# Feed-forward, linear attention, feed-forward, routed experts, rotary causal attention, routed experts

A Trainium2 kernel in raw Bass, and a series of changes to it. Each change is traced through the code, then its result is given.

The kernel keeps 2048 tokens resident in `x` and runs six residual layers over four chunks of 512 tokens, numbered `L` = 0 to 23. For each `L`, Vector's `norm` takes means and variances, Pool's `rstd` forms the inverse square root, Tensor and Scalar transpose the normalized chunk in `ln`, and Vector splits it into a high and a low part in `uh` and `ul`. Causal attention runs eight steps of twelve blocks: `score_max` works one step ahead to find row maxima, while `score` and Scalar's Exp work on the current step, and Pool's `alone` fills per-head key buffers returned by `kz`. Side work is spread over the blocks by the table `HOOKS`, which each engine reads at its own (s, k). All order between engines, and most order between Pool's own instructions, comes from counting semaphores with explicit `wait_ge` lines.

## The inputs

The reference program's inputs, by name, type and shape:

~~~text
L0_attn_x: float32 [2, 1024, 128]
L0_attn_Wq: float32 [128, 128]
L0_attn_Wk: float32 [128, 128]
L0_attn_Wv: float32 [128, 128]
L0_attn_Wp: float32 [128, 128]
L0_attn_bp: float32 [128]
L0_attn_conv_w: float32 [128, 3]
L0_attn_conv_b: float32 [128]
L0_ffn_ln_gamma: float32 [128]
L0_ffn_ln_beta: float32 [128]
L0_ffn_fc1_q: int32 [128, 512]
L0_ffn_fc1_scales: float32 [1, 512]
L0_ffn_fc1_bias: float32 [512]
L0_ffn_fc2_q: int32 [512, 128]
L0_ffn_fc2_scales: float32 [4, 128]
L0_ffn_fc2_bias: float32 [128]
L1_attn_w_qkv: float32 [128, 384]
L1_attn_w_proj: float32 [128, 128]
L1_ffn_router_w: float32 [16, 128]
L1_ffn_Wg: float32 [16, 128, 64]
L1_ffn_Wu: float32 [16, 128, 64]
L1_ffn_Wd: float32 [16, 64, 128]
L1_ffn_Sg: float32 [128, 256]
L1_ffn_Su: float32 [128, 256]
L1_ffn_Sd: float32 [256, 128]
L1_ffn_shared_gate_w: float32 [128, 1]
~~~

## The kernel

This version passes the check below. Parts that the changes do not touch are left out, as marked.

~~~python
import concourse.bass as bass
from concourse import mybir
from contextlib import ExitStack
F32 = mybir.dt.float32
F32R = mybir.dt.float32r
BF16 = mybir.dt.bfloat16
I32 = mybir.dt.int32
U32 = mybir.dt.uint32
ALU = mybir.AluOpType
ACT = mybir.ActivationFunctionType
AX = mybir.AxisListType
P = 128
D = 128
B, S = 2, 1024
TILES = B * S // P
CT = 4
CW = CT * P
NC = TILES // CT
H, HD = 16, 8
F = 512
FB = F // P
E_, FE, FS = 16, 64, 256
NU = E_ * FE // P + FS // P
NR = E_ + 1
EPS = 1e-5
TB = S // P
G, GH = 4, 4
SL = 32
SCALE = HD ** -0.5
FFN0, LIN, FFN1, MOE0, CAUSAL, MOE1 = range(6)
FFNS = (FFN0, FFN1)
MOES = (MOE0, MOE1)
W_Q, W_KV, W_QKV, W_R, W_END = 0, 128, 384, 768, 786
C_ID, C_MA, C_MB, C_BM, C_HS, C_IO, C_COS, C_SIN, C_SEL = 0, 128, 256, 384, 512, 528, 544, 608, 672
C_END = C_SEL + NU * P
S_S1, S_B1, S_GA, S_BE, S_CW, S_CB, S_END = 0, 4, 8, 9, 10, 13, 14
R_B2, R_BP, R_S2, R_END = 0, 128, 256, 768
B_BLOCKS = [(c, j) for c in range(2) for j in range(4 * c + 4)]
A_BLOCKS = [(3, 0), (2, 0), (1, 0), (0, 0), (4, 0), (5, 0), (6, 0), (7, 0), (7, 1), (6, 1), (5, 1), (4, 1)]
NBLK = len(B_BLOCKS)
STEPS = B * G
def schedule():
    at = {}
    def put(engine, s, k, stage, *args):
        s, k = s + k // NBLK, k % NBLK
        at.setdefault((engine, s, k), []).append((stage, *args))
    for s in range(-1, STEPS + 1):
        if s + 1 < STEPS:
            for half, k in ((0, 4), (1, 12)):
                put("dve", s, k, "negate", s + 1, half)
                put("pe", s, k + 1, "max", s + 1, half)
                put("dve", s, k + 2, "add", s + 1, half)
        if 0 <= s < STEPS:
            for c, k in ((0, 5), (1, 13)):
                last = s == STEPS - 1 and c == 1
                if last:
                    continue
                put("act", s, k, "yraw", s, c)
                put("pe", s, k + 2, "yout", s, c)
                put("dve", s, k + 3, "yout", s, c)
                if s % G == G - 1:
                    put("pe", s, k + 4, "final", s // G, c)
                    put("act", s, k + 4, "final", s // G, c)
                    put("pe", s, k + 5, "project", s // G, c)
                    put("dve", s, k + 6, "update", 4 * CAUSAL + 2 * (s // G) + c)
    for L, k in ((18, 2), (19, 6)):
        for engine in ("pe", "act", "dve"):
            put(engine, -1, k, "ln", L)
    for t in range(TB):
        k = 4 + 2 * t
        for engine in ("pe", "act"):
            if t:
                put(engine, 1, k, "parts", 1, t - 1)
            put(engine, 1, k, "qkv", 1, t)
        for engine in ("dve", "pool"):
            put(engine, 1, k, "rope", 1, t)
    for engine in ("pe", "act"):
        put(engine, 1, k + 2, "parts", 1, TB - 1)
    for s in range(2, STEPS):
        put("pool", s - 2, 7, "alone", s, 0)
        put("pool", s - 2, 11, "alone", s, 1)
    for engine in ("dve", "pool"):
        put(engine, 4, 1, "norm", 20)
        put(engine, 4, 9, "norm", 21)
    for engine in ("pe", "act", "dve"):
        put(engine, 7, 2, "ln", 20)
    return at
HOOKS = schedule()
def macaron(nc, x_in, wa_in, wp_in, gw_in, uw_in, dw_in, q1_in, q2_in, small_in, rows_in, const_in, out):
    ctx = ExitStack()
    with ctx:
        def sb(name, shape, dt=F32):
            return ctx.enter_context(nc.sbuf_tensor(name, shape, dt))
        def sem(name):
            return ctx.enter_context(nc.semaphore(name))
        x = sb("x", [P, TILES, D])
# ... lines 97 to 128 left out
        VX = 2 * TB * H * (HD + 1)
# ... lines 130 to 158 left out
        qta = sb("qta", [P, G + 2, S], F32R)
        kt = sb("kt", [P, G + 2, S], F32R)
        kza = [sb(f"kza{i}", [P, GH, CW], F32R) for i in range(3)]
        qtb = sb("qtb", [P, 2, S], F32R)
# ... lines 163 to 170 left out
        PADS = S + 2
# ... lines 172 to 187 left out
        bank = [ctx.enter_context(nc.psum_tensor(f"bank{i}", [P, CW], F32)) for i in range(8)]
        T, ACC = bank[0], bank[7]
# ... lines 190 to 210 left out
        s_full, kx_ready, o_full, yt_ready, yt_full, mix_ready = (
            sem("s_full"), sem("kx_ready"), sem("o_full"), sem("yt_ready"), sem("yt_full"), sem("mix_ready"))
        qkv_full, qkv_ready, stg_hi, stg_lo, stg_ready, v_ready = (
            sem("qkv_full"), sem("qkv_ready"), sem("stg_hi"), sem("stg_lo"), sem("stg_ready"), sem("v_ready"))
        stg_clear, kz_ready = sem("stg_clear"), sem("kz_ready")
        kt_full, kt_ready = sem("kt_full"), sem("kt_ready")
        a_full, a_free = sem("a_full"), sem("a_free")
# ... lines 218 to 222 left out
        def acc_done(L):
            p, c = divmod(L, 4)
            if p in FFNS:
                return down_done, FB * (L - 4 * p + 1) + (NC * FB if p == FFN1 else 0)
            if p in MOES:
                return down_done, 2 * NC * FB + NU * (c + 1) + (NC * NU if p == MOE1 else 0)
            return acc_ready, c + 1 + (NC if p == CAUSAL else 0)
        def slot(b, g):
            return (g + 2) % G if b == 0 else g + 2
        def kz(s, h, half):
            if s % 2 == 0 and half:
                return (uh, ul)[h // 2][:, h % 2 * CW:(h % 2 + 1) * CW]
            return kza[0 if s % 2 == 0 else 1 + half][:, h, :]
        def tok(c):
            return slice(c * CW, (c + 1) * CW)
        @block.sync
# ... lines 239 to 255 left out
        def _(pool):
            chain = [0]
            def link(ins):
                chain[0] += 1
                ins.then_inc(pch, 1)
                pool.wait_ge(pch, chain[0])
            def rstd(L):
                r = L % 2
                pool.wait_ge(stats_ready, L + 1)
                var = mv[:, r, :, 1]
                r1, r2, r3 = (rs[:, r, n, :] for n in range(3))
                t = rtmp[:, r, :]
                link(pool.tensor_scalar(t, var, EPS, None, ALU.add))
                p = pool.tensor_tensor(r1, t, nhalf[:, :], ALU.pow)
                if L // 4 not in FFNS:
                    p.then_inc(rstd_ready, 1)
                    if L // 4 == LIN:
                        xadd(L, bprow[:, :])
                    return
                link(p)
                link(pool.tensor_tensor(t, r1, r1, ALU.mult))
                link(pool.tensor_tensor(t, t, var, ALU.mult))
                link(pool.tensor_scalar(t, t, EPS, None, ALU.add))
                link(pool.tensor_tensor(r2, t, nhalf[:, :], ALU.pow))
                pool.tensor_tensor(r3, r1, r2, ALU.mult).then_inc(rstd_ready, 1)
                xadd(L, b2q[:, :])
            def xadd(L, row):
# ... lines 283 to 285 left out
                    pool.wait_ge(ub_ready, L % 4 + 1 + (4 if L // 4 == FFN1 else 0))
                xc = x[:, c * CT:(c + 1) * CT, :]
                pool.tensor_tensor(xc, xc, row.unsqueeze(1).to_broadcast([P, CT, D]), ALU.add).then_inc(xadd_ready, 1)
            def tile(b, i):
                n = TB * b + i
                pool.wait_ge(qkv_ready, n + 1)
                pool.tensor_copy(va[:, b, i, :, 0:HD],
                                 qkv[:, n % 2, 2 * D:].rearrange("p (h d) -> p h d", h=H)).then_inc(v_ready, 1)
                pool.wait_ge(stg_hi, n + 1)
                s = stg[:, n % 2, :, :].bitcast(F32)
                pool.tensor_copy(stg[:, n % 2, 0:H, HD:2 * HD], s[:, 0:H, 0:HD])
                pool.tensor_copy(stg[:, n % 2, H:, 2 * HD:3 * HD], s[:, H:, 0:HD]).then_inc(stg_ready, 1)
                pool.wait_ge(stg_ready, n + 1)
            def alone(s, half):
                b, g = divmod(s, G)
                pool.wait_ge(kt_ready, 2 * (TB * b + CT * (half + 1)))
                if s == 0 and half:
                    pool.wait_ge(qkv_full, TB)
                    pool.memset(uh[:, 0:2 * CW].bitcast(F32), 0.0)
                    link(pool.memset(ul[:, 0:2 * CW].bitcast(F32), 0.0))
                if s >= 2:
                    pool.wait_ge(b_full, ((s - 2) * NBLK + (12 if half else 8)) * GH)
                for h in range(GH):
                    r = slice(h * SL, (h + 1) * SL)
                    pool.tensor_copy(kz(s, h, half)[r, :], kt[r, slot(b, g), tok(half)].bitcast(F32))\
                        .then_inc(kz_ready, 1)
                    pool.wait_ge(kz_ready, GH * (2 * s + half) + h + 1)
            pool.memset(nhalf[:, :], -0.5)
            pool.memset(stm[:, :, :, :, :].bitcast(F32), 0.0)
            for z in kza:
                pool.memset(z[:, :, :].bitcast(F32), 0.0)
            pool.wait_ge(c_loaded, 16)
            pool.tensor_copy(identr[:, :], raw_c[:, C_ID:C_ID + P]).then_inc(consts, 1)
            pool.wait_ge(small_loaded, 32)
            pool.tensor_scalar(b2q[:, :], rows[:, R_B2:R_B2 + D], 0.25, None, ALU.mult)
            pool.tensor_copy(bprow[:, :], rows[:, R_BP:R_BP + D]).then_inc(consts, 1)
            rstd(0)
            rstd(1)
            pool.tensor_copy(identb[:, :], raw_c[:, C_ID:C_ID + P])
# ... lines 325 to 333 left out
            def low(part, hi, lo, raw, last=False):
                pool.wait_ge(hi_ready, part)
                pool.tensor_tensor(lo, raw, hi.bitcast(F32), ALU.subtract).then_inc(prep, 1)
# ... lines 337 to 341 left out
            for L in range(4, 20):
                if L == 16:
                    pool.wait_ge(x_ready, 4 * LIN + 4)
                    pool.memset(va[:, :, :, :, HD:HD + 1], 1.0)
                    pool.wait_ge(x_ready, 4 * FFN1 + 4)
                    link(pool.memset(stg[:, :, :, :].bitcast(F32), 0.0))
                    pool.memset(stg[:, :, H:, 3 * HD:3 * HD + 2].bitcast(F32), 1.0).then_inc(stg_clear, 1)
                if L < 18:
                    rstd(L)
            rstd(18)
            for i in range(TB):
                tile(0, i)
                if i == 1:
                    rstd(19)
                if i == CT + 1:
                    alone(0, 0)
            for s, half in ((0, 1), (1, 0), (1, 1)):
                alone(s, half)
            for s in range(-1, STEPS):
                for k in range(NBLK):
                    for todo in HOOKS.get(("pool", s, k), []):
                        if todo[0] == "rope":
                            tile(*todo[1:])
                        if todo[0] == "alone":
                            alone(*todo[1:])
                        if todo[0] == "norm":
                            rstd(todo[1])
                            pool.wait_ge(rstd_ready, todo[1] + 1)
            rstd(22)
            rstd(23)
        @block.scalar
        def _(act):
            chain = [0]
            def link(ins):
                chain[0] += 1
                ins.then_inc(ach, 1)
                act.wait_ge(ach, chain[0])
            act.dma_start(small[:, :], small_in).then_inc(small_loaded, 16)
            act.dma_start(rows, rows_in.to_broadcast([P, R_END])).then_inc(small_loaded, 16)
            act.dma_start(raw_c, const_in).then_inc(c_loaded, 16)
            act.dma_start(raw_a, wa_in).then_inc(a_loaded, 16)
            act.dma_start(wp[:, :, :].rearrange("p a n -> p (a n)"), wp_in).then_inc(a_loaded, 16)
            def ln(L):
                p, c = divmod(L, 4)
                act.wait_ge(ln_t, L + 1)
                if L >= 1:
                    act.wait_ge(split_ready, L)
                dst = ft[:, :]
                if p == LIN:
                    dst = uf[:, c // 2, 1 + (c % 2) * CW:1 + (c % 2 + 1) * CW]
                    act.wait_ge(prep, 3)
# ... lines 393 to 400 left out
            def ffn(p):
                for n in range(NC * FB):
                    k, m = n % FB, n + (16 if p == FFN1 else 0)
                    act.wait_ge(y_full, m + 1)
                    if m >= 4:
                        act.wait_ge(down_done, m - 3)
                    act.activation(hbuf[:, m % 4, :], bank[1 + m % 4][:, :], ACT.Silu,
                                   bias=small[:, S_B1 + k:S_B1 + k + 1],
                                   scale=small[:, S_S1 + k:S_S1 + k + 1]).then_inc(h_ready, 1)
                    if k == 1:
                        ln(4 * p + n // FB + 1)
            def linear(b):
                if b == 1:
                    ln(4 * LIN + 2)
                ln(4 * LIN + 2 * b + 1)
                for c in range(2):
                    n = 2 * b + c
                    act.wait_ge(q_full, n + 1)
                    if n >= 1:
                        act.wait_ge(kv_ready, 4 * b if c == 0 else 0) if b and c == 0 else act.wait_ge(qf_ready, n)
                    link(act.activation(neg[:, 0, :], bank[1 + c][:, :], ACT.Relu, scale=-1.0))
                    act.activation(neg[:, 1, :], neg[:, 0, :], ACT.Exp, scale=-1.0).then_inc(eq_ready, 1)
                for t in range(4):
                    n = 4 * b + t
                    act.wait_ge(kv_full, n + 1)
                    act.wait_ge(qf_ready, 2 * b + 2) if t == 0 else act.wait_ge(kv_ready, n)
                    kp = bank[3 + t % 2][:, :].rearrange("p (t n) -> p t n", t=2)[:, :, 0:D]
                    n0 = neg[:, 0, 0:2 * D].rearrange("p (t n) -> p t n", t=2)
                    n1 = neg[:, 1, 0:2 * D].rearrange("p (t n) -> p t n", t=2)
                    link(act.activation(n0, kp, ACT.Relu, scale=-1.0))
                    act.activation(n1, n0, ACT.Exp, scale=-1.0).then_inc(ek_ready, 1)
            def route(r):
                act.wait_ge(dd_ready, r + 1)
                act.activation(th[:, :, :], dd[:, :, :], ACT.Tanh, scale=0.5).then_inc(th_ready, 1)
            def weights(r):
                act.wait_ge(cw_full, r + 1)
                act.activation(cwt[:, r % 2, :], T[0:3 * NR, 0:CW // 2].bitcast(BF16), ACT.Copy)\
                    .then_inc(cwt_ready, 1)
            def moe(p):
# ... lines 440 to 442 left out
                for n in range(NC * NU):
                    c, u = divmod(n, NU)
                    m = n + (NC * NU if p == MOE1 else 0)
                    act.wait_ge(g_full, m + 1)
# ... lines 447 to 449 left out
                    L = 4 * p + c + 1
                    if u == 1 and L < 24:
                        ln(L)
                    if c < 3 and u == 5:
                        route(r0 + c + 1)
                    if c < 3 and u == 8:
                        weights(r0 + c + 1)
            def qkv_out(b, i):
# ... lines 458 to 464 left out
            def parts(b, i):
                n = TB * b + i
                for which, dst in enumerate((kt, qta)):
                    act.wait_ge(kt_full, 2 * n + which + 1)
                    src = bank[5] if b == 0 and which else T
                    act.activation(dst[:, 2 * b:2 * b + G, i * P:(i + 1) * P],
                                   src[:, :].rearrange("p (g t) -> p g t", g=G), ACT.Copy)\
                        .then_inc(kt_ready, 1)
            def causal():
                ln(17)
                for i in range(TB + 1):
                    if i < TB:
                        qkv_out(0, i)
                    if i >= 1:
                        parts(0, i - 1)
                for s in range(-1, STEPS):
                    for k, (c, j) in enumerate(B_BLOCKS):
                        if s >= 0:
                            blk = s * NBLK + k
                            w = min(CW, CW * (c + 1) - j * P)
                            for h in range(GH):
                                n = blk * GH + h
                                act.wait_ge(b_full, n + 1)
                                if h == 0 and blk >= 2:
                                    act.wait_ge(pv_done, blk - 1)
                                act.activation(pb[:, blk % 2, h, 0:w], bank[1 + n % 3][:, 0:w], ACT.Exp,
                                               scale=SCALE).then_inc(p_ready, 1)
                        for todo in HOOKS.get(("act", s, k), []):
                            if todo[0] == "ln":
                                ln(todo[1])
                            if todo[0] == "qkv":
                                qkv_out(*todo[1:])
                            if todo[0] == "parts":
                                parts(*todo[1:])
                            if todo[0] == "yraw":
                                yraw(*todo[1:])
                            if todo[0] == "final":
                                final(*todo[1:])
                yraw(STEPS - 1, 1)
                final(1, 1)
# ... lines 505 to 527 left out
            ln(8)
            ffn(FFN1)
            moe(MOE0)
            causal()
            moe(MOE1)
        @block.vector
        def _(dve):
            chain = [0]
            def link(ins):
                chain[0] += 1
                ins.then_inc(dch, 1)
                dve.wait_ge(dch, chain[0])
            def norm(L):
                p, c = divmod(L, 4)
                r = L % 2
                if p == 0:
                    dve.wait_ge(x_loaded[c], 16)
                else:
                    dve.wait_ge(x_ready, L - 3)
                for t in range(CT):
                    ins = dve.bn_stats(stats[:, t, :], x[:, c * CT + t, :])
                link(ins)
                for t in range(CT):
                    ins = dve.bn_aggr(mv[:, r, t, :], stats[:, t, :])
                ins.then_inc(stats_ready, 1)
                dve.wait_ge(rstd_ready, L + 1)
                dve.wait_ge(stats_ready, L + 1)
                if L >= 2:
                    dve.wait_ge(ln_t, L - 1)
                for t in range(CT):
                    ins = dve.tensor_scalar(hn[:, r, t, :], x[:, c * CT + t, :], mv[:, r, t, 0:1],
                                            rs[:, r, 2 if p in FFNS else 0, t:t + 1], ALU.subtract, ALU.mult)
                ins.then_inc(norm_ready, 1)
                if p in FFNS:
                    for t in range(CT):
                        ins = dve.tensor_scalar(ub[:, t, :], x[:, c * CT + t, :], mv[:, r, t, 0:1],
                                                rs[:, r, 0, t:t + 1], ALU.subtract, ALU.mult)
                    link(ins)
                    xc = x[:, c * CT:(c + 1) * CT, :]
                    dve.scalar_tensor_tensor(out=xc, in0=ub[:, :, :], scalar=0.5, in1=xc,
                                             op0=ALU.mult, op1=ALU.add).then_inc(ub_ready, 1)
            def split(L):
                p, c = divmod(L, 4)
                dve.wait_ge(ft_ready, L + 1)
                src = ft[:, :]
                if p == LIN:
                    src = uf[:, c // 2, 1 + (c % 2) * CW:1 + (c % 2 + 1) * CW]
                if L in (20, 21):
                    dve.wait_ge(b_full, 7 * NBLK * GH)
                link(dve.tensor_copy(uh[:, tok(c)], src))
                dve.tensor_tensor(ul[:, tok(c)], src, uh[:, tok(c)].bitcast(F32), ALU.subtract)\
                    .then_inc(split_ready, 1)
            def update(L, scale, acc=ACC):
                c = L % 4
                dve.wait_ge(*acc_done(L))
                if L < 12:
                    dve.wait_ge(xadd_ready, L + 1)
                xc = x[:, c * CT:(c + 1) * CT, :]
                dve.scalar_tensor_tensor(out=xc, in0=acc[:, :].rearrange("p (t d) -> p t d", t=CT), scalar=scale,
                                         in1=xc, op0=ALU.mult, op1=ALU.add).then_inc(x_ready, 1)
            def ffn(p):
                for c in range(NC):
                    split(4 * p + c + 1)
                    norm(4 * p + c + 2)
                    update(4 * p + c, 0.25)
            def linear(b):
                if b == 1:
                    split(4 * LIN + 2)
                split(4 * LIN + 2 * b + 1)
                norm(4 * LIN + 2 * b + 2)
                norm(4 * LIN + 2 * b + 3)
                for c in range(2):
                    n = 2 * b + c
                    dve.wait_ge(eq_ready, n + 1)
                    dve.scalar_tensor_tensor(out=qf[:, tok(c)], in0=bank[1 + c][:, :], scalar=0.0, in1=neg[:, 1, :],
                                             op0=ALU.max, op1=ALU.add).then_inc(qf_ready, 1)
                for t in range(4):
                    n = 4 * b + t
                    dve.wait_ge(ek_ready, n + 1)
                    kvp = bank[3 + t % 2][:, :].rearrange("p (t n) -> p t n", t=2)
                    n1 = neg[:, 1, 0:2 * D].rearrange("p (t n) -> p t n", t=2)
                    dve.scalar_tensor_tensor(out=kf[:, 2 * t:2 * t + 2, :], in0=kvp[:, :, 0:D], scalar=0.0, in1=n1,
                                             op0=ALU.max, op1=ALU.add)
# ... lines 611 to 642 left out
            def add_local(b, t):
# ... lines 644 to 648 left out
                if t % 2:
                    update(4 * LIN + 2 * b + t // 2, 1.0)
            def route(r):
                dve.wait_ge(lg_full, r + 1)
                if r >= 1:
                    dve.wait_ge(cs_ready, r)
                lv = T[:, 0:CT * 32].rearrange("p (t n) -> p t n", t=CT)
                dve.tensor_copy(dd[:, 1, :], lv[:, :, E_])
                dve.tensor_copy(lg[:, :, :], lv[:, :, 0:NR + 1]).then_inc(lg_ready, 1)
                dve.wait_ge(lg_ready, r + 1)
                for t in range(CT):
                    ins = dve.max(m8[:, t, :], lg[:, t, 0:E_])
                link(ins)
                for t in range(CT):
                    dve.max_index(ix[:, t, :], m8[:, t, :], lg[:, t, 0:E_])
                dve.tensor_tensor(dd[:, 0, :], m8[:, :, 0], m8[:, :, 1], ALU.subtract).then_inc(dd_ready, 1)
# ... lines 665 to 685 left out
            def moe(p):
# ... lines 687 to 689 left out
                for n in range(NC * NU):
                    c, u = divmod(n, NU)
                    m = n + (NC * NU if p == MOE1 else 0)
                    L = 4 * p + c
                    dve.wait_ge(sg_ready, m + 1)
                    link(dve.tensor_tensor(su[:, m % 2, :], sg[:, m % 2, :], bank[3 + m % 2][:, :], ALU.mult))
                    if m >= 3:
                        dve.wait_ge(down_done, 32 + m - 2)
                    dve.tensor_tensor(hbuf[:, m % 3, :], su[:, m % 2, :], bank[5 + m % 2][:, :], ALU.mult)\
                        .then_inc(hm_ready, 1)
                    if u == 1 and c > 0:
                        update(L - 1, 0.5)
                    if u == 1 and L + 1 < 24:
                        split(L + 1)
                    if u == 2 and L + 2 < 24:
                        norm(L + 2)
                    if c < 3 and u == 4:
                        route(r0 + c + 1)
                    if c < 3 and u == 5:
                        weigh(r0 + c + 1)
                update(4 * p + 3, 0.5)
            def tile(b, i):
                n = TB * b + i
                dve.wait_ge(qkv_ready, n + 1)
                dve.wait_ge(stg_clear, 1)
                if n >= 1:
                    dve.wait_ge(stg_lo, n)
                s = stg[:, n % 2, :, :]
                qk = qkv[:, n % 2, 0:2 * D].rearrange("p (h d) -> p h d", d=HD)
                cos = rope[:, 0, i, :].unsqueeze(1).to_broadcast([P, 2 * H, HD])
                dve.tensor_tensor(ra[:, :, :], qk, cos, ALU.mult)
                hh = HD // 2
                for a in range(2):
                    src = slice((1 - a) * hh, (2 - a) * hh)
                    dst = slice(a * hh, (a + 1) * hh)
                    sin = rope[:, 1, i, dst].unsqueeze(1).to_broadcast([P, 2 * H, hh])
                    ins = dve.tensor_tensor(rb[:, :, dst], qk[:, :, src], sin, ALU.mult)
                link(ins)
                link(dve.tensor_tensor(ra[:, :, :], ra[:, :, :], rb[:, :, :], ALU.add))
                if n >= 2:
                    dve.wait_ge(kt_full, 2 * n - 2)
                dve.tensor_copy(s[:, :, 0:HD], ra[:, :, :]).then_inc(stg_hi, 1)
                dve.wait_ge(stg_hi, n + 1)
                sf = s.bitcast(F32)
                dve.tensor_tensor(s[:, 0:H, 2 * HD:3 * HD], ra[:, 0:H, :], sf[:, 0:H, 0:HD], ALU.subtract)
                dve.tensor_tensor(s[:, H:, HD:2 * HD], ra[:, H:, :], sf[:, H:, 0:HD], ALU.subtract)\
                    .then_inc(stg_lo, 1)
            def negate(s, half):
                n = 2 * s + half
                b, g = divmod(s, G)
                t0 = half * CT
                dve.wait_ge(a_free, s * NBLK * GH + (4 if half == 0 else NBLK) * GH)
# ... lines 742 to 753 left out
            def add_max(s, half):
                n = 2 * s + half
                b, g = divmod(s, G)
                dve.wait_ge(mx_full, n + 1)
                dve.tensor_tensor(qtb[:, s % 2, tok(half)], T[:, :], qta[:, slot(b, g), tok(half)].bitcast(F32), ALU.add)\
                    .then_inc(qtb_ready, 1)
            def yout(s, c):
                n = 2 * s + c
                b, g = divmod(s, G)
                dve.wait_ge(yo_full, n + 1)
                if n >= 1:
                    dve.wait_ge(y_norm, n)
                v = T[:, :].rearrange("p (t h d) -> p t h d", t=CT, h=GH)
                if b:
                    dve.wait_ge(fin_full, c + 1)
                link(dve.reciprocal(yrec, v[:, :, :, HD]))
                dst = ytok[:, c * CT:(c + 1) * CT, g * GH * HD:(g + 1) * GH * HD]
                dve.tensor_tensor(dst.rearrange("p t (h d) -> p t h d", h=GH), v[:, :, :, 0:HD],
                                  yrec.unsqueeze(3).to_broadcast([P, CT, GH, HD]), ALU.mult)\
                    .then_inc(y_norm, 1)
            def causal():
                split(17)
                norm(18)
                for i in range(TB):
                    tile(0, i)
                    if i == 1:
                        norm(19)
                for s in range(-1, STEPS):
                    for k in range(NBLK):
                        if s + 1 < STEPS:
                            i, half = A_BLOCKS[k]
                            w = min(CW, (i + 1) * P - half * CW)
                            for h in range(GH):
                                n = ((s + 1) * NBLK + k) * GH + h
                                dve.wait_ge(a_full, n + 1)
                                src = bank[4 + n % 2][:, 0:w]
                                dst = mx[:, i, h, half:half + 1]
                                if i * P < half * CW + w:
                                    ins = dve.tensor_tensor_reduce(out=src, in0=src, in1=mask_qk[:, CW - w:],
                                                                   scale=1.0, scalar=-3e38, op0=ALU.add, op1=ALU.max,
                                                                   accum_out=dst)
                                else:
                                    ins = dve.tensor_reduce(dst, src, AX.X, ALU.max)
                                ins.then_inc(a_free, 1)
                        for todo in HOOKS.get(("dve", s, k), []):
                            if todo[0] == "ln":
                                split(todo[1])
                            if todo[0] == "norm":
                                norm(todo[1])
                            if todo[0] == "rope":
                                tile(*todo[1:])
                            if todo[0] == "negate":
                                negate(*todo[1:])
                            if todo[0] == "add":
                                add_max(*todo[1:])
                            if todo[0] == "yout":
                                yout(*todo[1:])
                            if todo[0] == "update":
                                update(todo[1], 1.0, T)
                yout(STEPS - 1, 1)
                update(4 * CAUSAL + 3, 1.0, T)
            dve.wait_ge(q_loaded, 32)
            dve.tensor_scalar(w1f[:, :], raw_q[:, 0, :], -128.0, None, ALU.add).then_inc(w1_ready, 1)
            norm(0)
            dve.wait_ge(w1_hi, 1)
            dve.tensor_tensor(w1l[:, :], w1f[:, :], w1h[:, :].bitcast(F32), ALU.subtract).then_inc(w2_ready, 1)
            dve.wait_ge(small_loaded, 32)
            dve.scalar_tensor_tensor(out=w2[:, :, :].rearrange("p k n -> p (k n)"), in0=raw_q[:, 1, :], scalar=-128.0,
                                     in1=rows[:, R_S2:R_S2 + F], op0=ALU.add, op1=ALU.mult).then_inc(w2_ready, 1)
            split(0)
            norm(1)
            ffn(FFN0)
            dve.wait_ge(prep, 3)
            dve.wait_ge(consts, 3)
            dve.memset(uf[:, :, 0:1], 0.0)
            dve.memset(uf[:, :, S + 1:S + 2], 0.0)
            link(dve.memset(vx[:, :, D:D + 1], 1.0))
            linear(0)
            linear(1)
            ffn(FFN1)
            moe(MOE0)
            causal()
            moe(MOE1)
        @block.tensor
        def _(pe):
            drain = [None]
            def t_take(drained, value):
                if drain[0]:
                    pe.wait_ge(*drain[0])
                drain[0] = (drained, value)
# ... lines 844 to 853 left out
            def acc_take(L):
                if L:
                    pe.wait_ge(x_ready, L)
            def ffn(p):
                if p:
                    pe.wait_ge(x_ready, 4 * p)
                for n in range(NC * FB + 2):
                    if n < NC * FB:
                        c, k = divmod(n, FB)
                        m = n + (16 if p == FFN1 else 0)
                        if k == 0:
                            pe.wait_ge(split_ready, 4 * p + c + 1)
                        if n >= 4:
                            pe.wait_ge(h_ready, m - 3)
                        f = slice(k * P, (k + 1) * P)
                        mm3(bank[1 + m % 4][:, :], w1h[:, f], w1l[:, f], uh[:, tok(c)], ul[:, tok(c)])\
                            .then_inc(y_full, 1)
                        if k == 1:
                            ln(4 * p + c + 1)
                    if n >= 2:
                        c, k = divmod(n - 2, FB)
                        m = n - 2 + (16 if p == FFN1 else 0)
                        if k == 0:
                            acc_take(4 * p + c)
                        pe.wait_ge(h_ready, m + 1)
                        for t in range(CT):
                            ins = pe.matmul(ACC[:, t * P:(t + 1) * P], hbuf[:, m % 4, t * P:(t + 1) * P], w2[:, k, :],
                                            start=(k == 0 and t == 0), stop=(k == FB - 1), skip_group_check=True)
                        ins.then_inc(down_done, 1)
            def linear(b):
                if b == 1:
                    ln(4 * LIN + 2)
                ln(4 * LIN + 2 * b + 1)
                pe.wait_ge(x_ready, 4 * LIN + 2 * b)
                pe.wait_ge(split_ready, 4 * LIN + 2 * b + 2)
                pe.wait_ge(prep, 1)
                for c in range(2):
                    mm3(bank[1 + c][:, :], wh[:, W_Q:W_Q + P], wl[:, W_Q:W_Q + P],
                        uh[:, tok(2 * b + c)], ul[:, tok(2 * b + c)]).then_inc(q_full, 1)
                for t in range(4):
                    if t >= 2:
                        pe.wait_ge(kv_ready, 4 * b + t - 1)
                    for e in range(2):
                        i = TB * b + 2 * t + e
                        ins = mm3(bank[3 + t % 2][:, e * 256:(e + 1) * 256], uh[:, i * P:(i + 1) * P],
                                  ul[:, i * P:(i + 1) * P], wh[:, W_KV:W_KV + 2 * P], wl[:, W_KV:W_KV + 2 * P])
                    ins.then_inc(kv_full, 1)
                for i in range(TB):
                    pe.wait_ge(kv_ready, 4 * b + i // 2 + 1)
                    ins = pe.matmul(bank[5][:, 0:D + 1], kf[:, i, :], vx[:, i, :], start=(i == 0), stop=(i == TB - 1))
                ins.then_inc(s_full, 1)
                pe.wait_ge(kx_ready, b + 1)
                pe.wait_ge(qf_ready, 2 * b + 2)
                for t in range(4):
                    for e in range(2):
                        i = 2 * t + e
                        ins = pe.matmul(bank[1 + t][:, e * 256:e * 256 + P + H], qf[:, i * P:(i + 1) * P], kx[:, :],
                                        start=True, stop=True)
                    ins.then_inc(o_full, 1)
                for t in range(4):
                    pe.wait_ge(yt_ready, 4 * b + t + 1)
                    if t >= 2:
                        pe.wait_ge(mix_ready, 4 * b + t - 1)
                    for e in range(2):
                        ins = pe.transpose(bank[5 + t % 2][:, 256 + e * P:256 + (e + 1) * P], yt[:, t % 2, e, :],
                                           ident[:, :])
                    ins.then_inc(yt_full, 1)
                    if t >= 1:
                        project(b, t - 1)
                project(b, 3)
                if b == 1:
                    ln(8)
            def project(b, t):
                pe.wait_ge(mix_ready, 4 * b + t + 1)
                pe.wait_ge(a_loaded, 32)
                L = 4 * LIN + 2 * b + t // 2
# ... lines 930 to 937 left out
            def route(L, r):
                pe.wait_ge(split_ready, L + 1)
                t_take(lg_ready, r + 1)
                c = L % 4
                for t in range(CT):
                    i = c * CT + t
                    ins = mm3(T[:, t * 32:t * 32 + NR + 1], uh[:, i * P:(i + 1) * P], ul[:, i * P:(i + 1) * P],
                              wh[:, W_R:W_END], wl[:, W_R:W_END])
                ins.then_inc(lg_full, 1)
# ... lines 947 to 954 left out
            def moe(p):
# ... lines 956 to 963 left out
                for n in range(NC * NU + 2):
                    if n < NC * NU:
                        c, u = divmod(n, NU)
                        m = m0 + n
                        L = 4 * p + c
# ... lines 969 to 1006 left out
            def parts(b, i):
                n = TB * b + i
                pe.wait_ge(stg_ready, n + 1)
                pe.wait_ge(stg_lo, n + 1)
                for which, first in enumerate((H, 0)):
# ... lines 1012 to 1018 left out
                    for g in range(G):
                        o = slot(b, g) - 2 * b
                        ins = pe.transpose(dst[:, o * P:(o + 1) * P].bitcast(F32R),
                                           stg[:, n % 2, first + g * GH:first + (g + 1) * GH, :]
# ... lines 1023 to 1032 left out
            def sums(blk):
                s, k = divmod(blk, NBLK)
                c, j = B_BLOCKS[k]
                b, g = divmod(s, G)
                w = min(CW, CW * (c + 1) - j * P)
                pe.wait_ge(p_ready, GH * (blk + 1))
                pe.wait_ge(v_ready, TB * (b + 1))
                y = 2 * s + c
                if j == 0 and y >= 2:
                    pe.wait_ge(ysb_ready, y - 1)
                for h in range(GH):
# ... lines 1044 to 1068 left out
            def causal():
# ... lines 1070 to 1076 left out
                def score(s, k, h):
                    c, j = B_BLOCKS[k]
                    b, g = divmod(s, G)
                    n = (s * NBLK + k) * GH + h
                    w = min(CW, CW * (c + 1) - j * P)
                    if h == 0:
                        pe.wait_ge(qtb_ready, 2 * s + c + 1)
                    if n >= 3:
                        pe.wait_ge(p_ready, n - 2)
                    ins = pe.matmul(bank[1 + n % 3][:, 0:w], kz(s, h, j // CT)[:, j % CT * P:(j % CT + 1) * P],
                                    qtb[:, s % 2, (c + 1) * CW - w:(c + 1) * CW], start=True, stop=True)
                    if j < 4 * c:
                        ins.then_inc(b_full, 1)
                def mask(s, k, h):
                    c, j = B_BLOCKS[k]
                    n = (s * NBLK + k) * GH + h
                    if j >= 4 * c:
                        pe.matmul(bank[1 + n % 3][:, 0:P], identb[:, :], mask_kq[:, :], start=False, stop=True,
                                  skip_group_check=True).then_inc(b_full, 1)
                def score_max(s, k, h):
                    i, half = A_BLOCKS[k]
                    b, g = divmod(s, G)
                    n = (s * NBLK + k) * GH + h
                    w = min(CW, (i + 1) * P - half * CW)
                    if h == 0 and g == 0 and k == 0:
                        pe.wait_ge(kt_ready, 2 * TB * (b + 1))
                    if h == 0 and k in (0, 8):
                        pe.wait_ge(kz_ready, GH * (2 * s + 1 + half))
                    if n >= 2:
                        pe.wait_ge(a_free, n - 1)
                    pe.matmul(bank[4 + n % 2][:, 0:w], qta[:, slot(b, g), i * P:(i + 1) * P],
                              kz(s, h, half)[:, 0:w], start=True, stop=True).then_inc(a_full, 1)
                for s in range(-1, STEPS):
                    for k in range(NBLK):
                        now, ahead = s >= 0, s + 1 < STEPS
                        for h in (0, 2):
                            if now:
                                score(s, k, h)
                            if ahead:
                                score_max(s + 1, k, h)
                            if now:
                                score(s, k, h + 1)
                                mask(s, k, h)
                                mask(s, k, h + 1)
                            if ahead:
                                score_max(s + 1, k, h + 1)
                            if now and h == 0 and s * NBLK + k >= 1:
                                sums(s * NBLK + k - 1)
                        for todo in HOOKS.get(("pe", s, k), []):
                            if todo[0] == "ln":
                                ln(todo[1])
# ... lines 1128 to 1177 left out
def kernel(**inputs):
# ... lines 1179 to 1184 left out
    def blocks(a):
        k = a.shape[0] // P
        return a.reshape(k, P, -1).transpose(1, 0, 2).reshape(P, -1)
    def experts(w, shared):
        return cat([w.transpose(1, 0, 2).reshape(D, -1), shared], 1)
# ... lines 1190 to 1209 left out
    args = [nc.dram_tensor(n, a.shape, mb.dt.from_np(a.dtype), kind="ExternalInput").ap() for n, a in arrays.items()]
    out = nc.dram_tensor("y_out", (B, S, D), mb.dt.float32, kind="ExternalOutput").ap()
# ... lines 1212 to 1215 left out
~~~

## The check

Each version is built for the chip and then run in the instruction-level simulator with its race detector on. The run must end, and the outputs must be finite and agree with the reference within bounds. A version can fail by a data race (a PSUM bank conflict among them), a semaphore race, a deadlock, NaN or inf, wrong values, a read of memory that it has not written, or a refusal by the build. The simulator fills memory that was never written with NaN and refuses most reads of bytes that still belong to an earlier tile.

## Change 1, to the kernel above

~~~diff
--- before.py
+++ after.py
@@ -366,7 +366,6 @@
                             alone(*todo[1:])
                         if todo[0] == "norm":
                             rstd(todo[1])
-                            pool.wait_ge(rstd_ready, todo[1] + 1)
             rstd(22)
             rstd(23)
         @block.scalar
~~~

The change removes the wait on `rstd_ready` that Pool makes after `rstd` in the "norm" branch of its `causal` loop. Two things are to be checked: whether the writes of `rtmp` and `rs` by a later `rstd` are ordered after the earlier `rstd` without that wait, and whether each `rstd_ready` count that Vector's `norm` waits for shows that `rs` for its own `L` is written.

Pool takes this branch twice, for `L` = 20 at (4, 1) and 21 at (4, 9). `r = L % 2` gives them slots 0 and 1 of `rtmp` and `rs`; the next writers are `rstd(22)` and `rstd(23)`. `rstd(22)` first waits for `stats_ready` at 23, which Vector posts in `norm(22)`. Earlier in Vector's program `norm(20)` passed `dve.wait_ge(rstd_ready, L + 1)` at 21, posted by the pow of `rstd(20)`. That pow has therefore completed, and `norm(21)` gives slot 1 the same chain.

Each `rstd` adds one to `rstd_ready`. `rstd(21)` issues nothing before `stats_ready` is 22, and Vector posts 22 after `norm(20)` saw `rstd_ready` at 21. Increment 22 can only be the pow of `rstd(21)`, so each count names its own `L`.

The Pool copies that follow, `alone(6, 0)` and `alone(6, 1)`, wait for `b_full` at 224 and 240. Tensor posts 224 behind an `a_free` wait that Vector meets only past `norm(20)`, and 240 behind one that Vector meets only past `norm(21)`, so the pow of `rstd(20)` precedes the copies of `alone(6, 0)` and the pow of `rstd(21)` those of `alone(6, 1)`.

Verdict: it passes the check.

Result: the version passed the check.

## Change 2, to the kernel above

~~~diff
--- before.py
+++ after.py
@@ -295,7 +295,6 @@
                 s = stg[:, n % 2, :, :].bitcast(F32)
                 pool.tensor_copy(stg[:, n % 2, 0:H, HD:2 * HD], s[:, 0:H, 0:HD])
                 pool.tensor_copy(stg[:, n % 2, H:, 2 * HD:3 * HD], s[:, H:, 0:HD]).then_inc(stg_ready, 1)
-                pool.wait_ge(stg_ready, n + 1)
             def alone(s, half):
                 b, g = divmod(s, G)
                 pool.wait_ge(kt_ready, 2 * (TB * b + CT * (half + 1)))
~~~

The change removes Pool's wait on `stg_ready` at the end of its `tile`. Two things are to be checked: whether the next writes to the same `stg` slot are ordered after Pool's copies through `kt_full` and `stg_hi`, and whether the `stg_ready` count that `parts` waits for shows that both of Pool's copies for that tile have landed.

The next user of slot n % 2 of `stg` is tile n + 2. Vector's first write there follows `dve.wait_ge(kt_full, 2 * n - 2)`, which for that tile is 2n + 2. Scalar consumes two such counts per tile, and Tensor's `parts` for tile n starts behind `pe.wait_ge(stg_ready, n + 1)`. So 2n + 2 lies behind Pool's copies of tile n. Pool's own copies of tile n + 2 wait for `stg_hi` at n + 3, posted by that Vector write.

`stg_ready` rises once per tile, on the second copy, and both copies span 128 partitions. The Trainium skill's "GPSIMD Engine Reference" has each core finish its share of one instruction before starting the next, and counts an instruction complete once all eight cores are done. Count n + 1 therefore shows both copies.

`alone` may now follow a tile directly. Its h = 0 copy sits on partitions 0 to 31, and the `kz_ready` wait after it holds the copies at higher partitions until all eight cores have passed the tile's copies.

Verdict: it passes the check.

Result: the version passed the check.

## Change 3, to the kernel above

~~~diff
--- before.py
+++ after.py
@@ -1101,7 +1101,7 @@
                     if h == 0 and g == 0 and k == 0:
                         pe.wait_ge(kt_ready, 2 * TB * (b + 1))
                     if h == 0 and k in (0, 8):
-                        pe.wait_ge(kz_ready, GH * (2 * s + 1 + half))
+                        pe.wait_ge(kz_ready, 2 * s + 1 + half)
                     if n >= 2:
                         pe.wait_ge(a_free, n - 1)
                     pe.matmul(bank[4 + n % 2][:, 0:w], qta[:, slot(b, g), i * P:(i + 1) * P],
~~~

The change makes `score_max` wait for `kz_ready` at `2 * s + 1 + half` instead of `GH` times that number. Two things are to be checked: whether that count shows that `alone(s, half)` has written all `GH` slices of its `kz` buffer, and whether the reads of `kz` in `score`, which have no `kz_ready` wait of their own, are covered by the wait in `score_max`.

`alone` adds one to `kz_ready` per copy, so four per call, and the first call is `alone(0, 0)`. For s = 0, half = 0 the new wait is 1, the h = 0 copy alone. Block k = 0 also waits for `kt_ready` at 16, which lies behind Tensor's `stg_ready` wait at 8 in `parts`. That is Pool's `tile(0, 7)`, issued after `alone(0, 0)` has waited for all its copies, so `kza[0]` is complete there.

Block k = 8 is `(7, 1)`, half = 1, and waits for 2 * 0 + 1 + 1 = 2. The second copy of `alone(0, 0)` already gives 2. `kz(0, 0, 1)` is `uh[:, 0:CW]`, which `alone(0, 1)` first clears with `pool.memset(uh[:, 0:2 * CW].bitcast(F32), 0.0)`, after `tile(0, 7)`. The remaining wait, `a_free` at 31, counts Vector's reductions. Tensor can read `uh` before the memset and the key copies have landed.

`score` is no better covered: before `score(0, 8, 0)` reads `uh`, Tensor has waited for `kz_ready` at no more than 3, still inside `alone(0, 0)`. That read comes one iteration later, so the `score_max` read is the first unordered one.

Verdict: it fails with a data race.

Result: the version failed with a data race.

~~~text
RaceCondition: Single-core race (core 0)
READ(uh) without proper synchronization with prior op WRITE(uh) which is Pool instruction #148, but this READ is only synchronized with Pool instructions through #147.
Prior Instruction I-353 :  PL Memset wait:S[qkv_full]>=8 out=[dt.float32@uh_set:[[2048, 128], [1, 1024]]] mode=Const constant=0 
Current Instruction I-6214 :  PE Matmult wait:S[a_free]>=31 out=[dt.float32@bank4_set:[[512, 128], [1, 512]]] in=[dt.float32r@uh_set:[[2048, 128], [1, 512]], dt.float32r@qta_set+2944:[[6144, 128], [1, 128]]] start_tensor_calc=True stop_tensor_calc=True tile_size=(128, 128) tile_position=(0, 0)  update:S[a_full]++1
~~~

## Change 4, to the kernel above

~~~diff
--- before.py
+++ after.py
@@ -79,9 +79,10 @@
     for s in range(2, STEPS):
         put("pool", s - 2, 7, "alone", s, 0)
         put("pool", s - 2, 11, "alone", s, 1)
-    for engine in ("dve", "pool"):
-        put(engine, 4, 1, "norm", 20)
-        put(engine, 4, 9, "norm", 21)
+    for L, k in ((20, 7), (21, 10)):
+        put("dve", 4, k, "moments", L)
+        put("pool", 4, k, "norm", L)
+        put("dve", 4, k + 2, "norm", L)
     for engine in ("pe", "act", "dve"):
         put(engine, 7, 2, "ln", 20)
     return at
~~~

The change replaces the "norm" hooks of layers 20 and 21 with a "moments" entry for Vector, a "norm" for Pool, and a Vector "norm" two blocks later. Two things are to be checked: whether Vector still raises `stats_ready` for each layer given the stages its loop dispatches, and whether Pool's wait for it in `rstd` lets `alone(6, 1)` run before `score_max` needs its `kz_ready` count.

Vector's loop has branches for "ln", "norm", "rope", "negate", "add", "yout" and "update", so a "moments" entry issues nothing. `norm` still holds the `bn_stats`, the `bn_aggr` and `ins.then_inc(stats_ready, 1)`. `norm(20)` runs at (4, 9), and `put` carries (4, 12) over to (5, 0) for `norm(21)`. They raise `stats_ready` from 20 to 21 and 22. Their `x_ready` waits, 17 and 18, are met by the updates of 16 at (3, 11) and 17 at (4, 7).

At (4, 7) Pool's list holds `alone(6, 0)` ahead of `rstd(20)`, since that `put` comes first. `alone(6, 0)` brings `kz_ready` to 4 * 13 = 52, which `score_max(6, 0, 0)` needs. `rstd(20)` then waits for Vector at (4, 9), and `rstd(21)` for Vector at (5, 0).

To reach (5, 0) Vector needs block 0 of step 6, which asks for 52 only. After `rstd(21)` Pool runs `alone(6, 1)`, whose `b_full` target 240 is the last block of step 4, already behind Tensor. It brings `kz_ready` to 56, and `score_max(6, 8, 0)` asks for 56 eight blocks later. No wait points backwards.

Verdict: it passes the check.

Result: the version passed the check.

## Change 5, on top of change 4

~~~diff
--- before.py
+++ after.py
@@ -538,7 +538,7 @@
                 chain[0] += 1
                 ins.then_inc(dch, 1)
                 dve.wait_ge(dch, chain[0])
-            def norm(L):
+            def moments(L):
                 p, c = divmod(L, 4)
                 r = L % 2
                 if p == 0:
@@ -551,6 +551,9 @@
                 for t in range(CT):
                     ins = dve.bn_aggr(mv[:, r, t, :], stats[:, t, :])
                 ins.then_inc(stats_ready, 1)
+            def norm(L):
+                p, c = divmod(L, 4)
+                r = L % 2
                 dve.wait_ge(rstd_ready, L + 1)
                 dve.wait_ge(stats_ready, L + 1)
                 if L >= 2:
@@ -589,13 +592,16 @@
             def ffn(p):
                 for c in range(NC):
                     split(4 * p + c + 1)
+                    moments(4 * p + c + 2)
                     norm(4 * p + c + 2)
                     update(4 * p + c, 0.25)
             def linear(b):
                 if b == 1:
                     split(4 * LIN + 2)
                 split(4 * LIN + 2 * b + 1)
+                moments(4 * LIN + 2 * b + 2)
                 norm(4 * LIN + 2 * b + 2)
+                moments(4 * LIN + 2 * b + 3)
                 norm(4 * LIN + 2 * b + 3)
                 for c in range(2):
                     n = 2 * b + c
@@ -703,6 +709,7 @@
                     if u == 1 and L + 1 < 24:
                         split(L + 1)
                     if u == 2 and L + 2 < 24:
+                        moments(L + 2)
                         norm(L + 2)
                     if c < 3 and u == 4:
                         route(r0 + c + 1)
@@ -774,10 +781,12 @@
                     .then_inc(y_norm, 1)
             def causal():
                 split(17)
+                moments(18)
                 norm(18)
                 for i in range(TB):
                     tile(0, i)
                     if i == 1:
+                        moments(19)
                         norm(19)
                 for s in range(-1, STEPS):
                     for k in range(NBLK):
@@ -799,6 +808,8 @@
                         for todo in HOOKS.get(("dve", s, k), []):
                             if todo[0] == "ln":
                                 split(todo[1])
+                            if todo[0] == "moments":
+                                moments(todo[1])
                             if todo[0] == "norm":
                                 norm(todo[1])
                             if todo[0] == "rope":
@@ -815,6 +826,7 @@
                 update(4 * CAUSAL + 3, 1.0, T)
             dve.wait_ge(q_loaded, 32)
             dve.tensor_scalar(w1f[:, :], raw_q[:, 0, :], -128.0, None, ALU.add).then_inc(w1_ready, 1)
+            moments(0)
             norm(0)
             dve.wait_ge(w1_hi, 1)
             dve.tensor_tensor(w1l[:, :], w1f[:, :], w1h[:, :].bitcast(F32), ALU.subtract).then_inc(w2_ready, 1)
@@ -822,6 +834,7 @@
             dve.scalar_tensor_tensor(out=w2[:, :, :].rearrange("p k n -> p (k n)"), in0=raw_q[:, 1, :], scalar=-128.0,
                                      in1=rows[:, R_S2:R_S2 + F], op0=ALU.add, op1=ALU.mult).then_inc(w2_ready, 1)
             split(0)
+            moments(1)
             norm(1)
             ffn(FFN0)
             dve.wait_ge(prep, 3)
@@ -1111,9 +1124,11 @@
                     for k in range(NBLK):
                         now, ahead = s >= 0, s + 1 < STEPS
                         for h in (0, 2):
+                            if ahead and h == 2:
+                                score_max(s + 1, k, h)
                             if now:
                                 score(s, k, h)
-                            if ahead:
+                            if ahead and h == 0:
                                 score_max(s + 1, k, h)
                             if now:
                                 score(s, k, h + 1)
~~~

The change splits Vector's `norm` into `moments` and `norm`, dispatches both from the hooks, and issues `score_max` before `score` at `h == 2`. Two things are to be checked: whether `mv` and `stats` stay intact from each `moments(L)` until the `rstd(L)` and `norm(L)` that depend on them, and whether the waits on `a_free` and `p_ready` can all be met in the new Tensor order.

`moments(20)` runs at (4, 7), `norm(20)` at (4, 9), `moments(21)` at (4, 10) and `norm(21)` at (5, 0). `mv` is indexed by `r = L % 2`, so 20 and 21 use slots 0 and 1. `stats` has one slot, but `norm(20)` waits for `stats_ready` at 21, posted by the last `bn_aggr` that reads it, before `moments(21)` writes it. `norm(20)` also waits for `rstd_ready` at 21, so Pool has read slot 0. The next writer of slot 0 is `moments(22)`, after the loop. Everywhere else `moments` stands directly before `norm`, which keeps the old sequence.

With m = (s + 1) * 12 + k, `score_max(s + 1, k, 2)` waits for `a_free` at 4m + 1. That is Vector's reduction of head 0, fed by the `score_max` of the `h == 0` pass. With q = s * 12 + k, `score(s, k, 2)` waits for `p_ready` at 4q, the previous block's Exp calls. `score(s, k, 3)` waits for 4q + 1, the Exp of head 0, whose `b_full` comes from `score` or `mask` in the `h == 0` pass. Every count depends on work that Tensor issued earlier.

Verdict: it passes the check.

Result: the version passed the check.
